# A change to a kernel

A Trainium2 kernel in raw Bass. Each change is traced through the code before it is run; then its result is given, and at the end why.

## The inputs

From the reference program:

~~~python
kernel_name = 'mk_decoder_preln_d1_seqx_r4_3ad1a2'
~~~

The reference program's inputs, by name, type and shape:

~~~text
x: float32 [4, 1024, 256]
ctx_1024: float32 [4, 77, 256]
mask_BxSxS2_ik1: int32 [4, 1024, 77]
L0_attn_Wq: float32 [256, 256]
L0_attn_bq: float32 [256]
L0_attn_Wk: float32 [256, 64]
L0_attn_bk: float32 [64]
L0_attn_Wv: float32 [256, 64]
L0_attn_bv: float32 [64]
L0_attn_Wo: float32 [256, 256]
L0_attn_bo: float32 [256]
L0_xattn_Wq: float32 [16, 256, 64]
L0_xattn_Wk: float32 [16, 256, 64]
L0_xattn_Wv: float32 [16, 256, 64]
L0_xattn_Wo: float32 [1024, 256]
L0_ffn_ln_scale: float32 [256]
L0_ffn_ln_bias: float32 [256]
L0_ffn_gate_w: float32 [8, 256]
L0_ffn_Wg: float32 [8, 256, 512]
L0_ffn_Wu: float32 [8, 256, 512]
L0_ffn_Wd: float32 [8, 512, 256]
L0_ffn_sWg: float32 [256, 512]
L0_ffn_sWu: float32 [256, 512]
L0_ffn_sWd: float32 [512, 256]
~~~

## The kernel

This version passes the check below. Parts that the changes do not touch are left out, as marked.

~~~python
import math
import concourse.bass as bass
from concourse import mybir
from contextlib import ExitStack
F32 = mybir.dt.float32
F32R = mybir.dt.float32r
BF16 = mybir.dt.bfloat16
I32 = mybir.dt.int32
U32 = mybir.dt.uint32
ALU = mybir.AluOpType
ACT = mybir.ActivationFunctionType
AX = mybir.AxisListType
P = 128
D = 256
KD = D // P
B = 4
S = 1024
TB = S // P
NT = B * TB
PRODUCTS = [(0, 0), (0, 1), (1, 0)]
LN_EPS = 1e-5
QUAD = 4
# ... lines 23 to 28 left out
NE = 8
TOP = 2
NTM = TOP * B * S // P + NE - 1
# ... lines 32 to 36 left out
HALF = 512
# ... lines 38 to 44 left out
def at(i, per, plus):
    return i * per + plus
def peeled(i, below):
    return isinstance(i, int) and i < below
def staggered(eng, n, lags, step):
    depth = max(lags) + 1
    low = depth + 1 + (depth + 1) % 2
    for s in range(low):
        step(lambda lag, s=s: (s - lag, (s - lag) % 2) if 0 <= s - lag < n else None)
# ... lines 54 to 58 left out
        step(lambda lag, s=s: (s - lag, (s - lag) % 2) if 0 <= s - lag < n else None)
# ... lines 60 to 67 left out
        for part, at_row in ((0, 0), (1, HD), (0, 2 * HD)):
# ... lines 69 to 75 left out
    X, ident, VA, q_parts, k_parts = T["X"], T["ident"], T["VA"], T["q_parts"], T["k_parts"]
# ... lines 77 to 79 left out
        def sem(name):
            return ctx.enter_context(nc.semaphore(name))
# ... lines 82 to 93 left out
        part = sb("part", [P, 2, 2, 3, HALF], F32R)
        psT = ctx.enter_context(nc.psum_tensor("psT", [P, 2, HALF], F32))
# ... lines 96 to 114 left out
        stored = T["q_stored"]
# ... lines 116 to 153 left out
            def step(quad):
                if t := quad(0):
                    i, e = t
                    pool.wait_ge(veps_done, at(i, 1, 1))
                    pool.tensor_tensor(rstd[:, e, :], var_eps[:, e, :], neg_half[:, :], ALU.pow).then_inc(rstd_done, 1)
                    pool.wait_ge(rstd_done, at(i, 1, 1))
# ... lines 160 to 251 left out
                def turn(q):
                    if t := quad(1):
                        i, e = t
                        pe.wait_ge(xn_done, at(i, QUAD, q + 1))
                        if not peeled(i, 1) or q >= 2:
                            pe.wait_ge(xnT_done, at(i, QUAD, q - 1))
                        for k in range(KD):
                            tr = pe.transpose(psT[:, q % 2, k * P:(k + 1) * P], xn[:, e, q, k * P:(k + 1) * P], ident[:, :])
                        tr.then_inc(tr_done, 1)
# ... lines 261 to 299 left out
        def sem(name):
            return ctx.enter_context(nc.semaphore(name))
# ... lines 302 to 332 left out
        def bank_of(slot, m):
            return (slot * 2 * NU + m) % RING
# ... lines 335 to 341 left out
            def load(i, slot):
                if not (isinstance(i, int) and i < SLOTS):
                    sp.wait_ge(pv_done, count(i, NC, -NC * (SLOTS - 1)))
                load_group(sp, T, i, slot)
            def rows(i, slot, half):
                sp.wait_ge(mt_done, 2 * i + half + 1)
                sp.dma_start(m_parts[i, half, :].rearrange("(u k n) -> k u n", k=4, n=32), max_parts_t[:, :]).then_inc(m_stored, 16)
                sp.wait_ge(m_stored, 16 * (2 * i + half + 1))
                for r in range(2):
                    sp.dma_start(QS.bitcast(F32)[r * ROWS + KQ:r * ROWS + KM, slot, :, half * HALF:(half + 1) * HALF],
                                 m_parts[i, half, :].rearrange("(j a r n) -> r j a n", j=2, r=2, n=HALF)[r]).then_inc(rows_set[half], 16)
# ... lines 353 to 500 left out
EARLY_TILES = 24
# ... lines 502 to 513 left out
    offset = T["place"]["QS"] + 4608
    for name, shape in (("wo_sb", [P, KD, D]), ("bo_sb", [P, D]), ("OT", [P, 2, NKV, P])):
        T[name] = nc.alloc_sbuf_tensor_at(name, shape, F32, offset=offset)
# ... lines 517 to 525 left out
def phase_self_out(nc, T):
    X, ident = T["X"], T["ident"]
    with ExitStack() as ctx:
        def sb(name, shape, dt=F32):
            return ctx.enter_context(nc.sbuf_tensor(name, shape, dt))
        def sem(name):
            return ctx.enter_context(nc.semaphore(name))
# ... lines 533 to 538 left out
        psR = ctx.enter_context(nc.psum_tensor("psR", [P, 2, HALF], F32))
        psU = ctx.enter_context(nc.psum_tensor("psU", [P, 2, HALF], F32))
        psY = ctx.enter_context(nc.psum_tensor("psY", [P, 2, HALF], F32))
# ... lines 542 to 547 left out
        y_done = sem("so_y_done")
# ... lines 549 to 552 left out
            def load(i, e):
                sp.wait_ge(rows_done, at(i, 1, -1))
                load_rows(sp, T, i, e)
# ... lines 556 to 597 left out
            def step(tile):
                if t := tile(0):
                    i, e = t
                    rows = psR[:, e, :].rearrange("p (h r) -> p h r", r=VW)
                    dve.wait_ge(rows_done, at(i, 1, 1))
                    if not peeled(i, 2):
                        dve.wait_ge(norm_done, at(i, 1, -1))
                        dve.wait_ge(turned, at(i, 1, -1))
                    dve.reciprocal(recip[:, e, :], rows[:, :, HD]).then_inc(recip_done, 1)
                    dve.wait_ge(recip_done, at(i, 1, 1))
                    dve.tensor_tensor(ON[:, e, :].rearrange("p (h d) -> p h d", d=HD), rows[:, :, 0:HD],
                                      recip[:, e, :].rearrange("p (h a) -> p h a", a=1).to_broadcast([P, NH, HD]),
                                      ALU.mult).then_inc(norm_done, 1)
                if t := tile(2):
                    i, e = t
                    dve.wait_ge(y_done, at(i, 1, 1))
                    dve.wait_ge(bias_added, at(i, 1, 1))
                    dve.tensor_tensor(X[:, i, :], psY[:, e, 0:D], X[:, i, :], ALU.add).then_inc(x_added, 1)
# ... lines 616 to 618 left out
            def copy(i, e):
                act.wait_ge(turned, at(i, 1, 1))
                if not peeled(i, 2):
                    act.wait_ge(y_done, at(i, 1, -1))
                act.activation(ONT[:, e, :, :], psU[:, e, 0:D].rearrange("p (k n) -> p k n", k=KD), ACT.Copy).then_inc(turned_in, 1)
# ... lines 624 to 630 left out
    offset = T["context_from"] = (nc.sbuf_usable_end - sum(4 * math.prod(shape[1:]) for shape in sizes.values())) // 32 * 32
    T["cx_products"] = nc.alloc_sbuf_tensor_at("cx_products", [P, B, KD, NPK * P], F32, offset=offset)
    for name, shape in sizes.items():
        T[name] = nc.alloc_sbuf_tensor_at(name, shape, F32, offset=offset)
# ... lines 635 to 643 left out
        part = (n - 1) % KD
        rows = T[w].rearrange("(k p) n -> p k n", p=P)
        size = rows.shape[1] // KD
        eng.dma_start(T[name][:, part * size:(part + 1) * size, :], rows[:, part * size:(part + 1) * size, :]).then_inc(T["cx_in"], 16)
def phase_context(nc, T):
    ident, VO, mx_kept, mx_in = T["ident"], T["VO"], T["mx_kept"], T["mx_in"]
    KX, cx, cxT, wk, wq, wv, wo, VX, VT = (T[f"cx_{n}"] for n in ("keys", "rows", "turned", "wk", "wq", "wv", "wo", "values", "products"))
    with ExitStack() as ctx:
        def sem(name):
            return ctx.enter_context(nc.semaphore(name))
# ... lines 654 to 687 left out
        def _(pe):
# ... lines 689 to 692 left out
            def by_heads(u, w, x, done):
                r, k = divmod(u % UNITS, KD)
                for h in range(2):
                    rows = slice(h * XD, (h + 1) * XD)
# ... lines 697 to 748 left out
        def _(dve):
            def low(u):
                r, k = divmod(u, KD)
                dve.wait_ge(high_in, u + 1)
                dve.tensor_tensor(pair_columns(MA[:, :, 1, k, :], r), pair_banks(u), pair_columns(MA[:, :, 0, k, :], r),
                                  ALU.subtract).then_inc(low_in, 1)
# ... lines 755 to 764 left out
            for n in range(1, BACK, 2):
                dve.wait_ge(r_done, n + 1)
                to, source = back(n)
                dve.tensor_copy(to, source).then_inc(r_in[1], 1)
        @block.scalar
        def _(act):
# ... lines 771 to 784 left out
            for n in range(0, BACK, 2):
                act.wait_ge(r_done, n + 1)
                to, source = back(n)
                act.activation(to, source, ACT.Copy).then_inc(r_in[0], 1)
def phase_cross(nc, T):
    X, XF, LG, ident, MX, VO = T["X"], T["XF"], T["LG"], T["ident"], T["MX"], T["VO"]
    mx_kept, mx_in = T["mx_kept"], T["mx_in"]
    with ExitStack() as ctx:
        def sb(name, shape, dt=F32):
            return ctx.enter_context(nc.sbuf_tensor(name, shape, dt))
        def sem(name):
            return ctx.enter_context(nc.semaphore(name))
# ... lines 797 to 822 left out
        psY = ctx.enter_context(nc.psum_tensor("psYx", [P, 1, HALF], F32))
# ... lines 824 to 853 left out
        y_done, y_in = sem("x_y_done"), sem("x_y_in")
# ... lines 855 to 860 left out
        def _(sp):
# ... lines 862 to 866 left out
            def load(i):
                if i >= 2:
                    sp.wait_ge(s_in, 3 * (i - 2) + 3)
                sp.dma_start(mask[:, i % 2, :], mk[i, :, :]).then_inc(mask_in[i % 2], 16)
# ... lines 871 to 891 left out
        def _(pool):
# ... lines 893 to 896 left out
            def step(tile):
# ... lines 898 to 909 left out
                if (t := tile(L_E)) and isinstance(t[0], int) and t[0] < len(T["shared_split"]):
                    n = t[0]
                    high, low = T["shared_split"][n]
# ... lines 913 to 923 left out
        def _(pe):
            def step(tile):
                def scores(banks):
                    if t := tile(L_S):
# ... lines 928 to 930 left out
                        for n in banks:
                            first, heads = SBANKS[n]
# ... lines 933 to 994 left out
        def _(dve):
# ... lines 996 to 1011 left out
            def add_eps(n, t):
                i, e = t
                _, _, source, source_done, out, done = norm(n, e)
                dve.wait_ge(source_done, at(i, 1, 1))
                dve.tensor_scalar(out, source[:, 1:2], LN_EPS, None, ALU.add).then_inc(done, 1)
            def step(tile):
# ... lines 1018 to 1100 left out
        def _(act):
            def step(tile):
# ... lines 1103 to 1144 left out
FI = 512
KF = FI // P
TOPK_EPS = 1e-5
EARLY_TILES = 24
LATE = NT - EARLY_TILES
END = EARLY_TILES + NTM
NALL = END + LATE
COPIES = 6
COUNT_AT = 3
HOT_AT = 7
HOT = 4
NHOT = NT // HOT
COLS = HOT * TOP
SPLIT_FROM = HOT_AT + NHOT + 1
PIECES = [1, 1, 2, 1, 2, 2, 2, 1]
def shared_places(nc, T):
    offset = (nc.sbuf_usable_end - 24 * 1024) // 32 * 32
    T["shared_from"] = offset
    T["shared_split"], T["shared_raw"] = [], []
    for name, shape in (("swg", [P, KD, FI]), ("swu", [P, KD, FI]), ("swd", [P, KF, D])):
        size = 4 * shape[1] * shape[2]
        high = nc.alloc_sbuf_tensor_at(f"{name}_high", shape, F32R, offset=offset)
        low = nc.alloc_sbuf_tensor_at(f"{name}_low", shape, F32R, offset=offset + size)
# ... lines 1168 to 1170 left out
def expert_places(nc, T):
    T["split"] = []
    for weight, tokens in (("WG", "X"), ("WU", "XF")):
        high, low = (nc.alloc_sbuf_tensor_at(f"m_{place}_split", [P, NE, KD, FI], F32R, offset=T["place"][place])
                     for place in (tokens, weight))
        T["split"].append((T[weight], high, low))
def phase_ffn(nc, T):
    ident, LG, WD, tile_expert, slots, tokens = (T[k] for k in ("ident", "LG", "WD", "tile_expert", "slots", "tokens"))
    xf_rows, acc = T["xf_rows"], T["acc"]
    out = T["out"].rearrange("b s d -> (b s) d")
    first = EARLY_TILES * P
    SPLIT, SHARED = T["split"], T["shared_split"]
    swd_kept_rows = T["swd_kept"]
    with ExitStack() as ctx:
        def sb(name, shape, dt=F32):
            return ctx.enter_context(nc.sbuf_tensor(name, shape, dt))
        def sem(name):
            return ctx.enter_context(nc.semaphore(name))
        def psum(name, banks):
            return ctx.enter_context(nc.psum_tensor(name, [P, banks, HALF], F32))
        place = [T["place"]["WD"]]
        def table(name, shape, dt=F32):
            t = nc.alloc_sbuf_tensor_at(name, shape, dt, offset=place[0])
            place[0] += -(-4 * math.prod(shape[1:]) // 32) * 32
# ... lines 1195 to 1200 stand in the diff
        assert nc.sbuf_base <= T["shared_from"]
        psG, psU, psT, psH, psY = psum("m_psG", 2), psum("m_psU", 2), psum("m_psT", 1), psum("m_psH", 1), psum("m_psY", 2)
        A3 = [P, NT, NE]
        top = table("r_top", [P, NT])
        ex = table("r_ex", A3)
# ... lines 1206 to 1212 left out
        both = table("r_both", A3)
        den = table("r_den", [P, NT])
        before = table("r_before", [P, P])
        ones = table("r_ones", [P, P])
        sums = table("r_sums", [P, 2, NT, NE])
        counts = table("r_counts", [P, NE])
        counts_i = table("r_counts_i", [P, NE], I32)
# ... lines 1220 to 1225 stand in the diff
        slot_i = table("r_slot_i", [P, NT, TOP], I32)
        weight = table("r_weight", [P, NT, TOP])
        token = table("r_token", [P, NT, TOP])
        tile_no = table("r_tile_no", [P, NTM])
        row_no = table("r_row_no", [P, P])
        pad_row = table("r_pad_row", [P, 1])
        pad = table("r_pad", [P, NTM])
# ... lines 1233 to 1242 stand in the diff
        ht_done, ht_high, ht_in = sem("m_ht_done"), sem("m_ht_high"), sem("m_ht_in")
        y_done, y_in = sem("m_y_done"), sem("m_y_in")
        added = sem("m_added")
        acc_in = [sem("m_acc_even"), sem("m_acc_odd")]
        stored = [sem("m_stored_even"), sem("m_stored_odd")]
        copied = sem("m_copied")
# ... lines 1249 to 1258 left out
        w_in, wd_in = sem("m_w_in"), sem("m_wd_in")
        w_high, w_low = sem("m_w_high"), sem("m_w_low")
        wd_high, wd_low = sem("m_wd_high"), sem("m_wd_low")
        swd_kept, swd_in = sem("m_swd_kept"), sem("m_swd_in")
        NCONST = 7
        block = ctx.enter_context(nc.Block())
        def shared(i):
            return isinstance(i, int) and (i < EARLY_TILES or i >= END)
        def number(i):
            return i if i < EARLY_TILES else i - NTM
        def of_slots(i):
# ... lines 1270 to 1284 stand in the diff
            return ap[:, :].rearrange("p (a n) -> p a n", a=1).to_broadcast([P, COLS, n])
        @block.sync
        def _(sp):
# ... lines 1288 to 1345 stand in the diff
        @block.gpsimd
        def _(pool):
            pool.memset(ones[:, :], 1.0).then_inc(const, 1)
            pool.wait_ge(const, 1)
            pool.affine_select(out=before[:, :], in_=ones[:, :], compare_op=ALU.is_gt, fill=0.0,
# ... lines 1351 to 1362 left out
            def gather(i):
                pool.wait_ge(t_done, i - 1)
                pool.indirect_dma_start(out=xt[:, i % 2, :], out_offset=None, in_=xf_rows,
                                        in_offset=bass.IndirectOffsetOnAxis(ap=tokens[:, of_slots(i):of_slots(i) + 1], axis=0)).then_inc(gathered[i % 2], 16)
            def add(i):
                pool.wait_ge(y_in, i + 1)
                if of_slots(i):
                    pool.wait_ge(added, 16 * of_slots(i))
                pool.indirect_dma_start(out=acc, out_offset=bass.IndirectOffsetOnAxis(ap=tokens[:, of_slots(i):of_slots(i) + 1], axis=0),
                                        in_=yt[:, i % 2, :], in_offset=None, compute_op=ALU.add).then_inc(added, 16)
            for q in range(NHOT):
                e = q % 2
                pool.wait_ge(hot_done, 2 * q + 2)
                pool.tensor_tensor(hot_tile[:, e, :, 1, :], hot_tile[:, e, :, 0, :], columns(weight, q, NTM), ALU.mult).then_inc(tile_hot, 1)
                pool.wait_ge(tile_hot, 2 * q + 1)
                pool.tensor_tensor(hot_tile[:, e, :, 0, :], hot_tile[:, e, :, 0, :], columns(token, q, NTM), ALU.mult).then_inc(tile_hot, 1)
            pool.wait_ge(slots_done, 5)
            gather(EARLY_TILES)
            for i in range(EARLY_TILES, END + 2):
                if i + 1 < END:
                    gather(i + 1)
                if i == EARLY_TILES + 2:
                    for e in range(2):
                        pool.wait_ge(stored[e], 16 * (EARLY_TILES // 2))
                if i >= EARLY_TILES + 2:
                    add(i - 2)
            pool.wait_ge(added, 16 * NTM)
        @block.tensor
# ... lines 1391 to 1445 stand in the diff
                    for k in range(KF):
                        for a, b in PRODUCTS:
                            mm = pe.matmul(psY[:, e_bank, 0:D], HL[a][:, e, k, :], SHARED[2][b][:, k, :],
                                           start=(k == 0 and (a, b) == PRODUCTS[0]), stop=(k == KF - 1 and (a, b) == PRODUCTS[-1]))
                    mm.then_inc(y_done, 1)
            def beside(s):
                if s == COUNT_AT:
                    pe.wait_ge(const, 2)
                    pe.wait_ge(chosen_done, 1)
                    flat = both[:, :, :].rearrange("p t e -> p (t e)")
                    pe.matmul(ps[:, 0, :, :].rearrange("p t e -> p (t e)"), before[:, :], flat, start=True, stop=True)
                    pe.matmul(ps[:, 1, :, :].rearrange("p t e -> p (t e)"), ones[:, :], flat, start=True, stop=True).then_inc(counted, 1)
                q = s - HOT_AT - 1
                if 0 <= q < NHOT:
                    pe.wait_ge(hot_done, 2 * q + 2)
                    pe.wait_ge(tile_hot, 2 * q + 2)
                    for c in range(COLS):
# ... lines 1463 to 1469 stand in the diff
                return ap.rearrange("p (t a) -> p t a", a=1).to_broadcast(A3)
            def over_t(ap):
                return ap.rearrange("p (a e) -> p a e", a=1).to_broadcast(A3)
            def route():
                n = [0]
# ... lines 1475 to 1480 left out
                dve.tensor_tensor(ex[:, :, :], LG[:, :, :], over_e(top[:, :]), ALU.subtract).then_inc(max_off, 1)
# ... lines 1482 to 1495 left out
                dve.tensor_tensor(both[:, :, :], chosen[:, 0, :, :], chosen[:, 1, :, :], ALU.add).then_inc(chosen_done, 1)
# ... lines 1497 to 1536 left out
                dve.scalar_tensor_tensor(slot_row[:, :, :], slot_tile[:, :, :], -float(P), slot_of[:, :, :], ALU.mult, ALU.add).then_inc(slots_done, 1)
# ... lines 1538 to 1541 left out
                dve.tensor_copy(tile_expert[:, :], expert[:, :]).then_inc(slots_done, 1)
            def one_hot(q):
# ... lines 1544 to 1548 left out
                dve.tensor_tensor(hot_tile[:, q % 2, :, 0, :], numbers(tile_no, NTM), columns(slot_tile, q, NTM), ALU.is_equal).then_inc(hot_done, 1)
            def slots_learn():
                dve.wait_ge(inverted, NHOT)
                dve.tensor_scalar(pad[:, :], inverse[:, 0:NTM], 0.0, pad_row[:, 0:1], ALU.is_equal, ALU.mult).then_inc(slots_done, 1)
                dve.tensor_copy(slots[:, :], inverse[:, NTM:2 * NTM]).then_inc(slots_done, 1)
                dve.wait_ge(slots_done, 4)
# ... lines 1555 to 1585 stand in the diff
                            dve.wait_ge(added, at(i, 16, -16 * (EARLY_TILES + 1)))
                        dve.tensor_scalar(yt[:, e, :], psY[:, e, 0:D], slots[:, bass.ds(of_slots(i), 1)], None, ALU.mult).then_inc(y_in, 1)
                    if has_parts(i):
                        x = dve.value_load(tile_expert[0:1, bass.ds(of_slots(i) + 1, 1)], min_val=0, max_val=NE - 1)
                        dve.wait_ge(wd_high, at(i, 1, 2 - EARLY_TILES))
                        dve.tensor_tensor(SHARED[2][1][:, :, :], WD[:, x, :, :], SHARED[2][0][:, :, :], ALU.subtract).then_inc(wd_low, 1)
            chain = route()
            def beside(s):
                for _ in range(PIECES[s] if s < len(PIECES) else 0):
                    next(chain, None)
                if 0 <= s - HOT_AT < NHOT:
                    one_hot(s - HOT_AT)
                if s == SPLIT_FROM:
# ... lines 1599 to 1629 stand in the diff
                        act.wait_ge(slots_done, 5)
                        act.wait_ge(wd_in, 16 * NE)
                        act.wait_ge(swd_kept, 32)
                    x = act.value_load(tile_expert[0:1, bass.ds(of_slots(i) + 1, 1)], min_val=0, max_val=NE - 1)
                    act.wait_ge(y_done, at(i, 1, 1))
                    act.activation(SHARED[2][0][:, :, :], WD[:, x, :, :], ACT.Copy).then_inc(wd_high, 1)
            def beside(s):
                if s == 0:
                    act.wait_ge(max_off, 1)
                    act.activation(ex[:, :, :], ex[:, :, :], ACT.Exp).then_inc(exp_done, 1)
                x = s - SPLIT_FROM
# ... lines 1641 to 1649 stand in the diff
            return nc.dram_tensor(name, shape, dt, kind="Internal").ap()
        T["place"] = {}
        def sb(stack, name, shape, dt=F32):
            T["place"][name] = -(-nc.sbuf_base // 32) * 32
            T[name] = stack.enter_context(nc.sbuf_tensor(name, shape, dt))
        T["q_parts"] = dram("q_parts", [B, 2, NKV, GH, HD, S], F32)
# ... lines 1656 to 1661 left out
        T["mx_in"] = ctx.enter_context(nc.semaphore("mx_in"))
# ... lines 1663 to 1665 left out
        sb(ctx, "ident", [P, P])
        with ExitStack() as attention:
# ... lines 1668 to 1671 left out
            with ExitStack() as stacks:
                sb(stacks, "QS", [P, SLOTS, GH // 2, S], F32R)
                sb(stacks, "KS", [P, SLOTS, S], F32R)
                T["q_stored"] = [stacks.enter_context(nc.semaphore(f"q_stored_{e}")) for e in ("even", "odd")]
# ... lines 1676 to 1696 left out
            sb(experts, "WD", [P, NE, KF, D])
            expert_places(nc, T)
            phase_ffn(nc, T)
def kernel(**inputs):
# ... lines 1701 to 1703 left out
    def rows(name):
        return np.ascontiguousarray(inputs[name])
# ... lines 1706 to 1728 left out
    T = {name: nc.dram_tensor(f"in_{name}", a.shape, mybir.dt.from_np(a.dtype), kind="ExternalInput").ap()
         for name, a in arrays.items()}
# ... lines 1731 to 1734 left out
~~~

## The check

Each version is built for the chip and then run in the instruction-level simulator with its race detector on. The run must end, and the outputs must be finite and agree with the reference within bounds. A version can fail by a data race, a semaphore race, a deadlock, NaN or inf, wrong values, a read of memory that it has not written, or a refusal by the build. The simulator fills memory that was never written with NaN and refuses most reads of bytes that still belong to an earlier tile. The race detector takes semaphore waits and drains, with what follows from them, as order. Queue order serves between TensorE's matmuls and transposes, except in the row-tile case below; on another engine it does not order a compute instruction's write after an earlier compute instruction's read, whatever the distance. It also counts as data races, when nothing orders them, two engines on one PSUM bank and 32-partition quadrant, reads included; two matmuls from different row tiles of one tiling mode into one bank and quadrant; and two Pool instructions in which different Q7 cores both read or both write the same 16 partitions, the cores being counted from each operand's start partition. A wait on an engine's compute instruction covers its earlier compute instructions. Most reads of SBUF or PSUM bytes last written under another tensor's name are refused, padding included.

## Change 1, to the kernel above

~~~diff
--- before.py
+++ after.py
@@ -1195,6 +1195,7 @@
             return t
         xt = sb("m_x", [P, 2, D])
         xT = [sb(f"m_xT{part}", [P, 2, KD, P], F32R) for part in range(2)]
+        turned_at = nc.sbuf_base - 4 * 2 * 2 * KD * P
         SG = sb("m_silu", [P, 2, FI])
         HL = [sb(f"m_hT{part}", [P, 2, KF, P], F32R) for part in range(2)]
         yt = sb("m_y", [P, 3, D])
@@ -1220,6 +1221,7 @@
         tiles = table("r_tiles", [P, NE])
         ends = table("r_ends", [P, 2, NE])
         slot = table("r_slot", A3)
+        routed = place[0]
         slot_of = table("r_slot_of", [P, NT, TOP])
         slot_tile = table("r_slot_tile", [P, NT, TOP])
         slot_row = table("r_slot_row", [P, NT, TOP])
@@ -1233,10 +1235,15 @@
         token_f = table("r_token_f", [P, NTM])
         expert = table("r_expert", [P, NTM])
         hot_row = table("r_hot_row", [P, 2, COLS, P])
-        hot_tile = table("r_hot_tile", [P, 2, COLS, 2, NTM])
-        assert place[0] <= T["place"]["WD"] + 4 * NE * KF * D
+        hot_tile = nc.alloc_sbuf_tensor_at("r_hot_tile", [P, 2, COLS, 2, NTM], F32, offset=T["place"]["WD"])
+        assert T["place"]["WD"] + 4 * 2 * COLS * 2 * NTM <= routed
+        last_wd = T["place"]["WD"] + 4 * (NE - 1) * KF * D
+        assert place[0] <= last_wd
+        xq = [nc.alloc_sbuf_tensor_at(f"m_xq{part}", [P, KD, HALF], F32R, offset=offset) for part, offset in enumerate((turned_at, last_wd))]
+        late_sum = nc.alloc_sbuf_tensor_at("m_late", [P, LATE, D], F32, offset=T["place"]["WD"])
         ps = psY[:, 1, :].rearrange("p (k t e) -> p k t e", k=2, e=NE)
         inverse = psY[:, 1, 0:2 * NTM]
+        first_in = sem("m_first_in")
         x_in, gathered = [sem("m_x_even"), sem("m_x_odd")], [sem("m_gathered_even"), sem("m_gathered_odd")]
         t_done, t_high, t_in = sem("m_t_done"), sem("m_t_high"), sem("m_t_in")
         g_done, u_done, silu_done, h_done = sem("m_g_done"), sem("m_u_done"), sem("m_silu_done"), sem("m_h_done")
@@ -1270,15 +1277,24 @@
             return i - EARLY_TILES
         def has_parts(i):
             return not isinstance(i, int) or EARLY_TILES <= i + 1 < END
-        def steps(step, eng, beside=lambda s: None):
-            for s in range(EARLY_TILES + 4):
-                step(lambda lag, s=s: (s - lag, (s - lag) % 2) if s >= lag else None)
-                beside(s)
+        QUADS = [QUAD * c for c in range(EARLY_TILES // QUAD)] + [END + QUAD * c for c in range(LATE // QUAD)]
+        assert EARLY_TILES % QUAD == 0 and LATE % QUAD == 0 and KF == QUAD
+        def bank_of(q):
+            return (psY if q < 2 else psH)[:, 0, q % 2 * D:(q % 2 + 1) * D]
+        def of_quad(q):
+            return slice(q * P, (q + 1) * P)
+        def whole(ap):
+            return ap.rearrange("p k n -> p (k n)")
+        def experts(t):
+            return t if t and not shared(t[0]) else None
+        def steps(step, eng):
+            for s in range(EARLY_TILES + 1, EARLY_TILES + 4):
+                step(lambda lag, s=s: (s - lag, (s - lag) % 2))
             with eng.Fori(EARLY_TILES // 2 + 2, END // 2) as j:
                 for e in range(2):
                     step(lambda lag, j=j, e=e: (j * 2 + (e - lag), (e - lag) % 2))
-            for s in range(END // 2 * 2, NALL + 2):
-                step(lambda lag, s=s: (s - lag, (s - lag) % 2) if s - lag < NALL else None)
+            for s in range(END // 2 * 2, END + 2):
+                step(lambda lag, s=s: (s - lag, (s - lag) % 2))
         def columns(ap, q, n):
             return ap[:, q * HOT:(q + 1) * HOT, :].rearrange("p t (c a) -> p (t c) a", a=1).to_broadcast([P, COLS, n])
         def numbers(ap, n):
@@ -1288,58 +1304,76 @@
             def rows(n):
                 return slice(n * P, (n + 1) * P)
             def load(i):
-                if i >= 2:
+                if i >= QUAD:
                     sp.wait_ge(t_done, i - 1)
                 sp.dma_start(xt[:, i % 2, :], xf_rows[rows(number(i)), :]).then_inc(x_in[i % 2], 16)
             def load_sum(n):
                 if n >= 3:
                     sp.wait_ge(stored[(n - 3) % 2], 16 * ((n - 3) // 2 + 1))
                 sp.dma_start(yt[:, n % 3, :], acc[rows(n), :]).then_inc(acc_in[n % 2], 16)
-            def store(i, to):
-                n = number(i)
-                sp.wait_ge(y_in, i + 1)
+            def store(n):
+                sp.wait_ge(y_in, n + 1)
                 if n >= 2:
                     sp.wait_ge(stored[n % 2], 16 * (n // 2))
-                sp.dma_start(to[rows(n), :], yt[:, n % 3, :]).then_inc(stored[n % 2], 16)
-            load(0)
-            load(1)
+                sp.dma_start(acc[rows(n), :], yt[:, n % 3, :]).then_inc(stored[n % 2], 16)
+                if n + 3 < EARLY_TILES:
+                    load_sum(n + 3)
+            def load_last_weights(x):
+                sp.dma_start(WD[:, x, :, :], T["Wd"][x, :, :].rearrange("(k p) n -> p k n", p=P)).then_inc(wd_in, 16)
+            def copy(n):
+                piece = slice(n * (first // COPIES), (n + 1) * (first // COPIES))
+                sp.dma_start(out[piece, :].rearrange("(p r) d -> p (r d)", p=P),
+                             acc[piece, :].rearrange("(p r) d -> p (r d)", p=P)).then_inc(copied, 16)
+            for i in range(2):
+                load(i)
+            for i in range(2):
+                sp.dma_start(SG[:, i, 0:D], xf_rows[rows(2 + i), :]).then_inc(first_in, 16)
+            for n in range(3):
+                load_sum(n)
+            for i in range(QUAD, QUAD + 2):
+                load(i)
             for part in range(2):
                 sp.dma_start(swd_kept_rows[part, :, :, :], SHARED[2][part].bitcast(F32)[:, :, :]).then_inc(swd_kept, 16)
-            for s in range(EARLY_TILES + 2):
-                if s + 2 < EARLY_TILES:
-                    load(s + 2)
+            for s in range(EARLY_TILES):
+                c, j = divmod(s, QUAD)
                 if s < NE:
                     for name in ("Wg", "Wu"):
                         sp.dma_start(T[name.upper()][:, s, :, :], T[name][s, :, :].rearrange("(k p) n -> p k n", p=P)).then_inc(w_in, 16)
-                if 0 <= s - SPLIT_FROM < NE:
+                if 0 <= s - SPLIT_FROM < NE - 1:
                     if s == SPLIT_FROM:
                         sp.wait_ge(slots_done, 5)
-                    sp.dma_start(WD[:, s - SPLIT_FROM, :, :],
-                                 T["Wd"][s - SPLIT_FROM, :, :].rearrange("(k p) n -> p k n", p=P)).then_inc(wd_in, 16)
-                if s >= 2:
-                    store(s - 2, acc)
-                if s < EARLY_TILES:
-                    load_sum(s)
-            for i in range(END, END + 3):
+                    load_last_weights(s - SPLIT_FROM)
+                if c and j == 0:
+                    for q in range(QUAD):
+                        store(s - QUAD + q)
+                if j == QUAD - 1 and c + 1 < EARLY_TILES // QUAD:
+                    for i in range(s + 3, s + 7):
+                        if i < EARLY_TILES:
+                            load(i)
+            sp.wait_ge(u_done, EARLY_TILES)
+            load_last_weights(NE - 1)
+            for n in range(EARLY_TILES - QUAD, EARLY_TILES):
+                store(n)
+            for i in range(END, END + QUAD):
                 load(i)
             sp.wait_ge(swd_kept, 32)
             sp.wait_ge(y_done, END)
             for part in range(2):
                 sp.dma_start(SHARED[2][part].bitcast(F32)[:, :, :], swd_kept_rows[part, :, :, :]).then_inc(swd_in, 16)
-            load(END + 3)
+            for i in range(END + QUAD, END + QUAD + 2):
+                load(i)
+            sp.wait_ge(wd_low, NTM)
             sp.wait_ge(added, 16 * NTM)
-            load_sum(EARLY_TILES)
-            load_sum(EARLY_TILES + 1)
+            sp.dma_start(late_sum[:, :, :], acc[first:NT * P, :].rearrange("(t p) d -> p t d", p=P)).then_inc(acc_in[0], 16)
+            for n in range(COPIES):
+                copy(n)
             for i in range(END, NALL):
-                if i + 4 < NALL:
-                    load(i + 4)
-                store(i, out)
-                if i + 2 < NALL:
-                    load_sum(number(i + 2))
-                if i - END < COPIES:
-                    piece = slice((i - END) * (first // COPIES), (i - END + 1) * (first // COPIES))
-                    sp.dma_start(out[piece, :].rearrange("(p r) d -> p (r d)", p=P),
-                                 acc[piece, :].rearrange("(p r) d -> p (r d)", p=P)).then_inc(copied, 16)
+                if i == END:
+                    for ahead in range(END + QUAD + 2, NALL):
+                        load(ahead)
+                n = number(i)
+                sp.wait_ge(y_in, i + 1)
+                sp.dma_start(out[rows(n), :], late_sum[:, n - EARLY_TILES, :]).then_inc(stored[n % 2], 16)
             sp.wait_ge(copied, 16 * COPIES)
             for e in range(2):
                 sp.wait_ge(stored[e], 16 * (NT // 2))
@@ -1391,55 +1425,109 @@
         def _(pe):
             def expert_of(i):
                 return pe.value_load(tile_expert[0:1, bass.ds(of_slots(i), 1)], min_val=0, max_val=NE - 1)
+            def turn(i, e, half=0):
+                for k in range(KD):
+                    mm = pe.transpose(psT[:, 0, half * D + k * P:half * D + (k + 1) * P], xt[:, e, k * P:(k + 1) * P], ident[:, :])
+                mm.then_inc(t_done, 1)
+            def turn_slots(i, e):
+                pe.wait_ge(gathered[e], at(i - e, 8, 16 - 8 * EARLY_TILES))
+                pe.wait_ge(t_in, at(i, 1, 0))
+                turn(i, e)
+            def turn_tokens(i, q):
+                if i >= 2:
+                    pe.wait_ge(t_in, i - 1)
+                if 2 <= i < QUAD:
+                    pe.wait_ge(first_in, 32)
+                    for k in range(KD):
+                        mm = pe.transpose(psT[:, 0, q % 2 * D + k * P:q % 2 * D + (k + 1) * P], SG[:, i - 2, k * P:(k + 1) * P], ident[:, :])
+                    mm.then_inc(t_done, 1)
+                else:
+                    n = number(i)
+                    pe.wait_ge(x_in[i % 2], 16 * (n // 2 + (n < QUAD)))
+                    turn(i, i % 2, q % 2)
+            def hidden(i, j):
+                pe.wait_ge(t_in, i - j + QUAD)
+                for n, (bank, done, read) in enumerate(((psG, g_done, silu_done), (psU, u_done, h_done))):
+                    if i >= 2:
+                        pe.wait_ge(read, i - 1)
+                    for k in range(KD):
+                        for a, b in PRODUCTS:
+                            mm = pe.matmul(bank[:, i % 2, :], SHARED[n][b][:, k, j * P:(j + 1) * P], xq[a][:, k, :],
+                                           start=(k == 0 and (a, b) == PRODUCTS[0]), stop=(k == KD - 1 and (a, b) == PRODUCTS[-1]))
+                    mm.then_inc(done, 1)
+            def last(i, j, tiles):
+                if tiles[0] == 0:
+                    pe.wait_ge(ht_in, i + 1)
+                    if j == 0:
+                        if i:
+                            pe.wait_ge(y_in, i)
+                        if i == END:
+                            pe.wait_ge(swd_in, 32)
+                for q in tiles:
+                    for a, b in PRODUCTS:
+                        mm = pe.matmul(bank_of(q), whole(HL[a][:, i % 2, :, :])[:, of_quad(q)], SHARED[2][b][:, j, :],
+                                       start=(j == 0 and q % 2 == 0 and (a, b) == PRODUCTS[0]), stop=(j == KF - 1 and (a, b) == PRODUCTS[-1]))
+                if tiles[-1] == QUAD - 1:
+                    mm.then_inc(y_done, 1)
+            def turn_ahead(ahead, tiles):
+                for q in tiles:
+                    if ahead == EARLY_TILES and q == 0:
+                        turn_slots(ahead, 0)
+                    elif ahead != EARLY_TILES and ahead < NALL:
+                        turn_tokens(ahead + q, q)
+            def quad(i0, ahead):
+                for j in range(KF):
+                    i = i0 + j
+                    hidden(i, j)
+                    if j == KF - 1:
+                        turn_ahead(ahead, (0, 1))
+                    if j:
+                        last(i - 1, j - 1, range(QUAD))
+                    if j == KF - 1:
+                        last(i, j, range(1))
+                        turn_ahead(ahead, (2, 3))
+                        last(i, j, range(1, QUAD))
+                    beside(i)
             def step(tile):
-                if tile(1) and not shared(tile(1)[0]):
-                    if peeled(tile(1)[0], EARLY_TILES + 1):
+                if t := experts(tile(1)):
+                    if peeled(t[0], EARLY_TILES + 1):
                         pe.wait_ge(slots_done, 5)
-                    expert = expert_of(tile(1)[0])
-                if t := tile(2):
+                    expert = expert_of(t[0])
+                if t := experts(tile(2)):
                     i, e = t
                     pe.wait_ge(h_done, at(i, 1, 1))
-                    if not peeled(i, 1):
-                        pe.wait_ge(ht_in, at(i, 1, 0))
+                    pe.wait_ge(ht_in, at(i, 1, 0))
+                    if peeled(i, EARLY_TILES + 1):
+                        pe.wait_ge(y_in, EARLY_TILES)
                     for k in range(KF):
                         mm = pe.transpose(psH[:, 0, k * P:(k + 1) * P], SG[:, e, k * P:(k + 1) * P], ident[:, :])
                     mm.then_inc(ht_done, 1)
-                if t := tile(1):
+                if t := experts(tile(1)):
                     i, e = t
                     if isinstance(i, int) and i == EARLY_TILES:
                         pe.wait_ge(w_low, 2 * NE)
                     pe.wait_ge(t_in, at(i, 1, 1))
                     for n, (bank, done, read) in enumerate(((psG, g_done, silu_done), (psU, u_done, h_done))):
-                        if not peeled(i, 2):
-                            pe.wait_ge(read, at(i, 1, -1))
+                        pe.wait_ge(read, at(i, 1, -1))
                         for k in range(KD):
                             for a, b in PRODUCTS:
-                                w = SHARED[n][b][:, k, :] if shared(i) else SPLIT[n][1 + b][:, expert, k, :]
-                                mm = pe.matmul(bank[:, e, :], xT[a][:, e, k, :], w, start=(k == 0 and (a, b) == PRODUCTS[0]),
-                                               stop=(k == KD - 1 and (a, b) == PRODUCTS[-1]))
+                                mm = pe.matmul(bank[:, e, :], xT[a][:, e, k, :], SPLIT[n][1 + b][:, expert, k, :],
+                                               start=(k == 0 and (a, b) == PRODUCTS[0]), stop=(k == KD - 1 and (a, b) == PRODUCTS[-1]))
                         mm.then_inc(done, 1)
                 if t := tile(0):
                     i, e = t
-                    if shared(i):
-                        pe.wait_ge(x_in[e], 16 * (number(i) // 2 + 1))
+                    if experts(t):
+                        turn_slots(i, e)
                     else:
-                        pe.wait_ge(gathered[e], at(i - e, 8, 16 - 8 * EARLY_TILES))
-                    if not peeled(i, 1):
-                        pe.wait_ge(t_in, at(i, 1, 0))
-                    for k in range(KD):
-                        mm = pe.transpose(psT[:, 0, k * P:(k + 1) * P], xt[:, e, k * P:(k + 1) * P], ident[:, :])
-                    mm.then_inc(t_done, 1)
-                if t := tile(2):
-                    i, e = t
-                    if not shared(i):
-                        pe.wait_ge(wd_low, at(i, 1, 1 - EARLY_TILES))
-                    elif i == END:
-                        pe.wait_ge(swd_in, 32)
+                        for q in range(2 * (i - END), 2 * (i - END) + 2):
+                            turn_tokens(END + q, q)
+                if t := experts(tile(2)):
+                    i, e = t
+                    pe.wait_ge(wd_low, at(i, 1, 1 - EARLY_TILES))
                     pe.wait_ge(ht_in, at(i, 1, 1))
                     if peeled(i, EARLY_TILES + 1):
                         e_bank = 0
-                        if i:
-                            pe.wait_ge(y_in, i)
+                        pe.wait_ge(y_in, i)
                     else:
                         e_bank = e
                         pe.wait_ge(y_in, at(i, 1, -1))
@@ -1463,7 +1551,11 @@
                         mm = pe.matmul(inverse, hot_row[:, q % 2, c, :], hot_tile[:, q % 2, c, :, :].rearrange("p v n -> p (v n)"),
                                        start=(q == 0 and c == 0), stop=(q == NHOT - 1 and c == COLS - 1))
                     mm.then_inc(inverted, 1)
-            steps(step, pe, beside)
+            turn_ahead(0, range(QUAD))
+            for i0 in QUADS:
+                if i0 == END:
+                    steps(step, pe)
+                quad(i0, i0 + QUAD)
         @block.vector
         def _(dve):
             def over_e(ap):
@@ -1555,31 +1647,71 @@
                 dve.scalar_tensor_tensor(token_f[:, :], inverse[:, 0:NTM], float(NT * P), pad[:, :], ALU.add, ALU.add).then_inc(hot_done, 1)
                 dve.wait_ge(hot_done, 2 * NHOT + 1)
                 dve.tensor_copy(tokens[:, :], token_f[:, :]).then_inc(slots_done, 1)
+            def turned_slots(i, e):
+                dve.wait_ge(t_high, at(i, 1, 1))
+                dve.tensor_tensor(xT[1][:, e, :, :], psT[:, 0, 0:D].rearrange("p (k n) -> p k n", n=P), xT[0][:, e, :, :],
+                                  ALU.subtract).then_inc(t_in, 1)
+            def turned_tokens(i, q):
+                dve.wait_ge(t_high, i + 1)
+                dve.tensor_tensor(xq[1][:, :, of_quad(q)], psT[:, 0, q % 2 * D:(q % 2 + 1) * D].rearrange("p (k n) -> p k n", n=P),
+                                  xq[0][:, :, of_quad(q)], ALU.subtract).then_inc(t_in, 1)
+            def gated(i, e):
+                dve.wait_ge(silu_done, at(i, 1, 1))
+                dve.wait_ge(u_done, at(i, 1, 1))
+                dve.tensor_tensor(SG[:, e, :], psU[:, e, :], SG[:, e, :], ALU.mult).then_inc(h_done, 1)
+            def low(i):
+                dve.wait_ge(ht_high, i + 1)
+                dve.tensor_tensor(whole(HL[1][:, i % 2, :, :]), SG[:, i % 2, :], whole(HL[0][:, i % 2, :, :]), ALU.subtract).then_inc(ht_in, 1)
+            def take_in(i0, tiles):
+                dve.wait_ge(y_done, i0 + QUAD)
+                for q in tiles:
+                    n = number(i0 + q)
+                    if i0 < EARLY_TILES:
+                        dve.wait_ge(acc_in[n % 2], 16 * (n // 2 + 1))
+                        to = yt[:, n % 3, :]
+                    else:
+                        dve.wait_ge(acc_in[0], 16 * (EARLY_TILES // 2 + 1))
+                        to = late_sum[:, n - EARLY_TILES, :]
+                    dve.tensor_tensor(to, bank_of(q), to, ALU.add).then_inc(y_in, 1)
+            def turned_ahead(ahead, tiles):
+                for q in tiles:
+                    if ahead == EARLY_TILES and q == 0:
+                        turned_slots(ahead, 0)
+                    elif ahead != EARLY_TILES and ahead < NALL:
+                        turned_tokens(ahead + q, q)
+            def quad(i0, before, ahead):
+                for j in range(KF):
+                    i = i0 + j
+                    if j == 0 and before is not None:
+                        take_in(before, range(QUAD - 1))
+                    gated(i, i % 2)
+                    if j == KF - 1:
+                        turned_ahead(ahead, (0, 1))
+                    low(i)
+                    if j == 0 and before is not None:
+                        take_in(before, range(QUAD - 1, QUAD))
+                    if j == KF - 1:
+                        turned_ahead(ahead, (2, 3))
+                    beside(i)
             def step(tile):
-                if t := tile(2):
+                if t := experts(tile(2)):
                     i, e = t
                     dve.wait_ge(ht_high, at(i, 1, 1))
                     dve.tensor_tensor(HL[1][:, e, :, :], psH[:, 0, :].rearrange("p (k n) -> p k n", n=P), HL[0][:, e, :, :],
                                       ALU.subtract).then_inc(ht_in, 1)
-                if t := tile(1):
-                    i, e = t
-                    dve.wait_ge(silu_done, at(i, 1, 1))
-                    dve.wait_ge(u_done, at(i, 1, 1))
-                    dve.tensor_tensor(SG[:, e, :], psU[:, e, :], SG[:, e, :], ALU.mult).then_inc(h_done, 1)
+                if t := experts(tile(1)):
+                    gated(*t)
                 if t := tile(0):
                     i, e = t
-                    dve.wait_ge(t_high, at(i, 1, 1))
-                    dve.tensor_tensor(xT[1][:, e, :, :], psT[:, 0, 0:D].rearrange("p (k n) -> p k n", n=P), xT[0][:, e, :, :],
-                                      ALU.subtract).then_inc(t_in, 1)
+                    if experts(t):
+                        turned_slots(i, e)
+                    else:
+                        for q in range(2 * (i - END), 2 * (i - END) + 2):
+                            turned_tokens(END + q, q)
                 if t := tile(2):
                     i, e = t
-                    dve.wait_ge(y_done, at(i, 1, 1))
-                    if shared(i):
-                        n = number(i)
-                        bank = 0 if i < EARLY_TILES else e
-                        dve.wait_ge(acc_in[n % 2], 16 * (n // 2 + 1))
-                        dve.tensor_tensor(yt[:, n % 3, :], psY[:, bank, 0:D], yt[:, n % 3, :], ALU.add).then_inc(y_in, 1)
-                    else:
+                    if experts(t):
+                        dve.wait_ge(y_done, at(i, 1, 1))
                         if peeled(i, EARLY_TILES + 2):
                             dve.wait_ge(stored[(i - 3) % 2], 16 * ((i - 3) // 2 + 1))
                         else:
@@ -1599,31 +1731,73 @@
                     slots_learn()
                 x = s - SPLIT_FROM
                 if 0 <= x < NE:
-                    for m, (w, high, low) in enumerate(SPLIT):
+                    for m, (w, high, small) in enumerate(SPLIT):
                         dve.wait_ge(w_high, 2 * x + m + 1)
-                        dve.tensor_tensor(low[:, x, :, :], w[:, x, :, :], high[:, x, :, :], ALU.subtract).then_inc(w_low, 1)
-            steps(step, dve, beside)
+                        dve.tensor_tensor(small[:, x, :, :], w[:, x, :, :], high[:, x, :, :], ALU.subtract).then_inc(w_low, 1)
+            turned_ahead(0, range(QUAD))
+            for i0 in QUADS:
+                if i0 == END:
+                    take_in(EARLY_TILES - QUAD, range(QUAD))
+                    steps(step, dve)
+                quad(i0, i0 - QUAD if i0 not in (0, END) else None, i0 + QUAD)
+            take_in(NALL - QUAD, range(QUAD))
         @block.scalar
         def _(act):
+            def turned_slots(i, e):
+                act.wait_ge(t_done, at(i, 1, 1))
+                act.wait_ge(u_done, EARLY_TILES if peeled(i, EARLY_TILES + 1) else at(i, 1, -1))
+                act.activation(xT[0][:, e, :, :], psT[:, 0, 0:D].rearrange("p (k n) -> p k n", n=P), ACT.Copy).then_inc(t_high, 1)
+            def turned_tokens(i, q):
+                act.wait_ge(t_done, i + 1)
+                if i >= QUAD:
+                    act.wait_ge(u_done, i - q)
+                if i - q == END:
+                    act.wait_ge(wd_low, NTM)
+                act.activation(xq[0][:, :, of_quad(q)], psT[:, 0, q % 2 * D:(q % 2 + 1) * D].rearrange("p (k n) -> p k n", n=P),
+                               ACT.Copy).then_inc(t_high, 1)
+            def turned_ahead(ahead, tiles):
+                for q in tiles:
+                    if ahead == EARLY_TILES and q == 0:
+                        turned_slots(ahead, 0)
+                    elif ahead != EARLY_TILES and ahead < NALL:
+                        turned_tokens(ahead + q, q)
+            def quad(i0, ahead):
+                for j in range(KF):
+                    i = i0 + j
+                    act.wait_ge(g_done, i + 1)
+                    if i >= 2:
+                        act.wait_ge(ht_in, i - 1)
+                    act.activation(SG[:, i % 2, :], psG[:, i % 2, :], ACT.Silu).then_inc(silu_done, 1)
+                    if j == KF - 1:
+                        turned_ahead(ahead, (0, 1))
+                    act.wait_ge(h_done, i + 1)
+                    if i >= 2:
+                        act.wait_ge(y_done, i - 1)
+                    act.activation(whole(HL[0][:, i % 2, :, :]), SG[:, i % 2, :], ACT.Copy).then_inc(ht_high, 1)
+                    if j == KF - 1:
+                        turned_ahead(ahead, (2, 3))
+                    beside(i)
             def step(tile):
-                if t := tile(2):
-                    i, e = t
-                    act.wait_ge(ht_done, at(i, 1, 1))
-                    if not peeled(i, 2):
-                        act.wait_ge(y_done, at(i, 1, -1))
+                if t := experts(tile(2)):
+                    i, e = t
+                    act.wait_ge(ht_done, at(i, 1, 1 - EARLY_TILES))
+                    act.wait_ge(y_done, at(i, 1, -1))
                     act.activation(HL[0][:, e, :, :], psH[:, 0, :].rearrange("p (k n) -> p k n", n=P), ACT.Copy).then_inc(ht_high, 1)
-                if t := tile(1):
+                if t := experts(tile(1)):
                     i, e = t
                     act.wait_ge(g_done, at(i, 1, 1))
-                    if not peeled(i, 2):
-                        act.wait_ge(ht_done, at(i, 1, -1))
+                    if peeled(i, EARLY_TILES + 2):
+                        act.wait_ge(ht_in, i - 1)
+                    else:
+                        act.wait_ge(ht_done, at(i, 1, -1 - EARLY_TILES))
                     act.activation(SG[:, e, :], psG[:, e, :], ACT.Silu).then_inc(silu_done, 1)
                 if t := tile(0):
                     i, e = t
-                    act.wait_ge(t_done, at(i, 1, 1))
-                    if not peeled(i, 2):
-                        act.wait_ge(u_done, at(i, 1, -1))
-                    act.activation(xT[0][:, e, :, :], psT[:, 0, 0:D].rearrange("p (k n) -> p k n", n=P), ACT.Copy).then_inc(t_high, 1)
+                    if experts(t):
+                        turned_slots(i, e)
+                    else:
+                        for q in range(2 * (i - END), 2 * (i - END) + 2):
+                            turned_tokens(END + q, q)
                 if (t := tile(2)) and has_parts(t[0]):
                     i, e = t
                     if peeled(i, EARLY_TILES):
@@ -1641,9 +1815,13 @@
                 if 0 <= x < NE:
                     if x == 0:
                         act.wait_ge(w_in, 16 * 2 * NE)
-                    for w, high, low in SPLIT:
+                    for w, high, small in SPLIT:
                         act.activation(high[:, x, :, :], w[:, x, :, :], ACT.Copy).then_inc(w_high, 1)
-            steps(step, act, beside)
+            turned_ahead(0, range(QUAD))
+            for i0 in QUADS:
+                if i0 == END:
+                    steps(step, act)
+                quad(i0, i0 + QUAD)
 def decoder_layer(nc, T):
     with ExitStack() as ctx:
         def dram(name, shape, dt):
~~~

### Trace

**Step 1. The hunks in order.**
- 1195: `turned_at`, the start of the two `xT` tensors.
- 1220, 1233: `hot_tile` moves to the start of WD. `xq[0]` lies over `xT`, `xq[1]` over expert 7's WD block, `late_sum` over WD. New semaphore `first_in`.
- 1270: `QUADS`, `bank_of` (halves of psY bank 0 and psH), `steps` limited to expert tiles.
- 1288: SP order: loads into `xt` and SG, `load_sum` moved into `store`, stores four at a time, `late_sum`.
- 1391, 1463: PE `turn_tokens` (psT halves), `hidden`, `last`, `quad`.
- 1555, 1599: DVE `turned_tokens`, `take_in`, `quad`.
- - 1599, 1641: ACT equivalents, with `ht_done` recounted from EARLY_TILES.

**Step 2. Constants.** NT = 32 and NTM = 64 + 7 = 71. END = 95, LATE = 8, NALL = 103. QUADS = 0, 4, 8, 12, 16, 20, 95, 99. NHOT = 8 and SPLIT_FROM = 16. `steps` runs s = 25, 26, 27, then the loop covers s = 28..93, then 94, 95, 96.

**Step 3. t_done numbering.** PE turns tiles 0..3 ahead. Quads 0..16 turn tiles 4..23, and quad 20 turns slot tile 24. `steps` turns 25..94, then 95, 96 at s=95 and 97, 98 at s=96. Quad 95 turns 99..102. The total is 103, one per tile, and `t_done >= i + 1` names tile i.

**Step 4. SBUF overlays.** Each `xT` is 2·2·128·4 = 2048 bytes, so the pair is 4096, and `xq[0]` is 2·512·4 = 4096. Could `xT` be written while `xq[0]` is still read? `act.wait_ge(u_done, EARLY_TILES if peeled(i, EARLY_TILES + 1) ...)` holds tile 24 until `hidden(23)` has finished, and tile 25 waits for `u_done >= 24`. In the other direction, tile 95 waits for `u_done >= 95`, which covers all expert matmuls. Both directions close.

`xq[1]` starts at WD + 28672 and fills exactly the last 4096 bytes. `sp.wait_ge(u_done, EARLY_TILES)` precedes `load_last_weights(NE - 1)`. Later, `act.wait_ge(wd_low, NTM)` precedes the ACT write, and DVE follows through t_high. The overlay holds.

**Step 5. hot_tile.** It takes 2·8·2·71·4 = 9088 bytes. The printed tables before `routed` add up to 6560 bytes, and those at 1206 to 1212 are left out, so the first assert cannot be totalled. Which of the overlaid tables are dead at s=7 also depends on unseen lines of `route` and `one_hot`. No fault is claimed here.

**Step 6. psT at the first trips.** `psum("m_psT", 1)` is [P, 1, 512] fp32, which is 2048 bytes per partition, one bank. `turn` writes columns `half * D + k * P`, so half 0 is columns 0..255 and half 1 is columns 256..511 of the same bank on the same 128 partitions.

PE begins with `turn_ahead(0, range(QUAD))`:
- i=0: no t_in wait; `x_in[0] >= 16`; writes half 0; t_done becomes 1.
- i=1: `if i >= 2` is false, so there is no t_in wait; `x_in[1] >= 16`; writes half 1; t_done becomes 2.

ACT's `turned_tokens(0, 0)` has `act.wait_ge(t_done, i + 1)`, so t_done >= 1, and then reads psT half 0.

Does anything order ACT's read of half 0 against PE's transposes of tile 1? ACT waits only for tile 0. For tile 1, PE waits only for SP's load. Neither waits for the other, so nothing closes the question.

**Step 7. A later trip.** For i=2, `pe.wait_ge(t_in, i - 1)` asks for t_in >= 1, which means tile 0 was consumed. ACT and DVE reads of tile 1 (half 1) remain unordered with PE's write of tile 2 (half 0). The removed code had `pe.wait_ge(t_in, at(i, 1, 0))`, which required the previous tile to be consumed. That wait survives only in `turn_slots`.

DVE's `turned_tokens(0, 0)` reads psT after t_high >= 1, while ACT's tile 1 read needs only t_done >= 2. That is a second unordered pair of engines on the bank. The Trainium skill's page on PSUM says that two engines on one bank and quadrant collide even at disjoint columns, reads against reads included, and that ordering must go by bank and quadrant. Different halves therefore do not save it.

**Step 8. Other PSUM banks.** psG and psU take bank i % 2. `hidden` waits for silu_done or h_done >= i - 1, so tile i-2 is consumed. Reads of tile i-1 are in the other bank.

`bank_of(0)` and `bank_of(1)` share psY bank 0, and `bank_of(2)` and `bank_of(3)` share psH. For i=4, `last(4, 0, ...)` waits for y_in >= 4, after all four `take_in` reads. Within a bank, `start` is set only for the even q at j=0. The odd q finds the bits clear and overwrites. `inverse` and `ps` are in psY bank 1. These accesses are ordered.

**Step 9. SP against DVE at s=16.** Stores 8..11 run at s=12 and issue `load_sum(11)` to `load_sum(14)`. `load_sum(15)` is issued only by `store(12)`, in SP's s=16 trip. Before it in that trip stands `sp.wait_ge(slots_done, 5)`.

Who gives the fifth increment? It is `slots_learn`, called by DVE's `beside(16)`. In DVE's `quad(16, 12, 20)`, `take_in(12, range(3, 4))` comes before `beside(16)`. It needs n=15, so `acc_in[1] >= 16 * (7 + 1)` = 128. The odd loads issued so far are 1, 3, ..., 13, seven of them, giving 112. SP waits for DVE and DVE waits for SP: a certain deadlock at tile 16.

**Step 10. Remaining places.** `first_in` reaches 32 from two DMAs, and PE waits for 32. SG is overwritten by ACT only after g_done of the first quad, which follows those transposes on PE. `ht_done` counts only expert tiles, and `at(i, 1, 1 - EARLY_TILES)` gives 1 for tile 24. The tail reads acc after `added >= 16 * NTM`. None of these adds an earlier fault.

**Step 11. Weighing.** Two faults were found. The psT bank conflict is unordered on every schedule and is met at tiles 0 and 1, on the first transposes of the phase. The cycle over `slots_done` and `acc_in[1]` is also certain but stands at tile 16, long after. The expected first failure is the race detector reporting PE and ACT (or DVE) on psT's bank, with the deadlock as the alternative.

Verdict before the run: it fails with a data race (chance of passing: 2 in 100).

### Result

The version failed with a data race.

~~~text
PsumBankConflict: PSUM bank conflict (core 0): Activation READ(m_psT) and the earlier PE WRITE(m_psT) both use PSUM bank 4, partitions 0-31, and nothing orders them: the earlier instruction is PE instruction #6092 and engine Activation is only synchronized with PE instructions through #6090.
Prior Instruction I-16137 :  PE Matmult out=[dt.float32@m_psT_set+384:[[512, 128], [1, 128]]] in=[dt.float32@ident_set:[[128, 128], [1, 128]], dt.float32@m_x_set+384:[[512, 128], [1, 128]]] start_tensor_calc=True stop_tensor_calc=True is_transpose=True tile_size=(128, 128) tile_position=(0, 0)  update:S[m_t_done]++1
Current Instruction I-18523 : ACT Activation wait:S[m_t_done]>=1 out=[dt.float32r@m_xq0_15204_set:[[1024, 128], [512, 2], [1, 128]]] in=[dt.float32@m_psT_set:[[512, 128], [1, 256]], 0, 1, 0] func=ActivationFunctionType.Copy  update:S[m_t_high]++1
~~~

## Why change 1 failed

Another version passed the same check. Against the failing version (the hunks that bear on the fault; 5 others are left out):

~~~diff
--- before.py
+++ after.py
@@ -1281,6 +1281,8 @@
         assert EARLY_TILES % QUAD == 0 and LATE % QUAD == 0 and KF == QUAD
         def bank_of(q):
             return (psY if q < 2 else psH)[:, 0, q % 2 * D:(q % 2 + 1) * D]
+        def turned_bank(i, q):
+            return psG[:, (i - q) % 2, 0:D] if q % 2 else psT[:, 0, 0:D]
         def of_quad(q):
             return slice(q * P, (q + 1) * P)
         def whole(ap):
@@ -1425,26 +1427,26 @@
         def _(pe):
             def expert_of(i):
                 return pe.value_load(tile_expert[0:1, bass.ds(of_slots(i), 1)], min_val=0, max_val=NE - 1)
-            def turn(i, e, half=0):
+            def turn(to, rows):
                 for k in range(KD):
-                    mm = pe.transpose(psT[:, 0, half * D + k * P:half * D + (k + 1) * P], xt[:, e, k * P:(k + 1) * P], ident[:, :])
+                    mm = pe.transpose(to[:, k * P:(k + 1) * P], rows[:, k * P:(k + 1) * P], ident[:, :])
                 mm.then_inc(t_done, 1)
             def turn_slots(i, e):
                 pe.wait_ge(gathered[e], at(i - e, 8, 16 - 8 * EARLY_TILES))
                 pe.wait_ge(t_in, at(i, 1, 0))
-                turn(i, e)
+                turn(psT[:, 0, 0:D], xt[:, e, :])
             def turn_tokens(i, q):
                 if i >= 2:
                     pe.wait_ge(t_in, i - 1)
+                if q == 1 and i >= QUAD:
+                    pe.wait_ge(silu_done, i - 2)
                 if 2 <= i < QUAD:
                     pe.wait_ge(first_in, 32)
-                    for k in range(KD):
-                        mm = pe.transpose(psT[:, 0, q % 2 * D + k * P:q % 2 * D + (k + 1) * P], SG[:, i - 2, k * P:(k + 1) * P], ident[:, :])
-                    mm.then_inc(t_done, 1)
+                    turn(turned_bank(i, q), SG[:, i - 2, 0:D])
                 else:
                     n = number(i)
                     pe.wait_ge(x_in[i % 2], 16 * (n // 2 + (n < QUAD)))
-                    turn(i, i % 2, q % 2)
+                    turn(turned_bank(i, q), xt[:, i % 2, :])
             def hidden(i, j):
                 pe.wait_ge(t_in, i - j + QUAD)
                 for n, (bank, done, read) in enumerate(((psG, g_done, silu_done), (psU, u_done, h_done))):
@@ -1653,7 +1655,7 @@
                                   ALU.subtract).then_inc(t_in, 1)
             def turned_tokens(i, q):
                 dve.wait_ge(t_high, i + 1)
-                dve.tensor_tensor(xq[1][:, :, of_quad(q)], psT[:, 0, q % 2 * D:(q % 2 + 1) * D].rearrange("p (k n) -> p k n", n=P),
+                dve.tensor_tensor(xq[1][:, :, of_quad(q)], turned_bank(i, q).rearrange("p (k n) -> p k n", n=P),
                                   xq[0][:, :, of_quad(q)], ALU.subtract).then_inc(t_in, 1)
             def gated(i, e):
                 dve.wait_ge(silu_done, at(i, 1, 1))
@@ -1751,9 +1753,7 @@
                 act.wait_ge(t_done, i + 1)
                 if i >= QUAD:
                     act.wait_ge(u_done, i - q)
-                if i - q == END:
-                    act.wait_ge(wd_low, NTM)
-                act.activation(xq[0][:, :, of_quad(q)], psT[:, 0, q % 2 * D:(q % 2 + 1) * D].rearrange("p (k n) -> p k n", n=P),
+                act.activation(xq[0][:, :, of_quad(q)], turned_bank(i, q).rearrange("p (k n) -> p k n", n=P),
                                ACT.Copy).then_inc(t_high, 1)
             def turned_ahead(ahead, tiles):
                 for q in tiles:
~~~

The rule comes from a skill page and the message: two engines on one PSUM bank and quadrant need an order, even at disjoint columns. `m_psT` is one 2048-byte bank.

`turn(i, i % 2, q % 2)` puts tile 0 in columns 0..255 and tile 1 in 256..511. For tile 1, `if i >= 2:` skips the only t_in wait. ACT's read of tile 0 waits only for `t_done >= 1`. The reported PE write goes to `m_psT_set+384` from `m_x_set+384`: 256 + 128, so tile 1 with k=1. ACT's wait reaches only PE #6090 and the write is #6092, so neither waits for the other. From tile 2 on, `pe.wait_ge(t_in, i - 1)` still leaves the previous tile's readers free.

The repair is `turned_bank`, used by PE, ACT and DVE: odd q goes to psG, even q to psT. Among token tiles, the `t_in >= i - 1` wait then covers the reads of the last turned tile in the same bank. `pe.wait_ge(silu_done, i - 2)` protects psG: at i=5 it asks for 3, so ACT has read the gate product that `hidden(2)` put in bank 0. This is a cure.

A chip would be harmed when the accesses overlap: the PSUM page reports `PSUM_COLLISION`, status 1004 and mostly wrong data for colliding reads. Not run on a chip.

The trace in hindsight. The forecast was right. Step 6 decided it, naming the very pair in the message; step 7 found the removed wait. 

Step 9's deadlock recounts correctly: seven odd loads give 112 against 128. It was not run, since the race came first, and the passing version does not have it.

Step 4 used `act.wait_ge(wd_low, NTM)` to order the overlay but missed its cost. At s=95 ACT waits there for 71, while the 71st `wd_high`, for i=93, stands later in the same ACT step and DVE needs it for the 71st `wd_low`. That is another deadlock, not run; the passing version drops the ACT wait.

Step 5 rested on left-out lines; the pass settles only that the other version builds and runs in the simulator, and the printed hunks do not show whether its overlay is the same.

To carry over. When a change splits a one-bank PSUM tile into halves so that a producer may run one tile ahead, check that every write to the bank waits for the other engines' reads of either half, since disjoint columns give no protection.
